# Cross-attention, decayed causal self-attention and a soft mixture of experts

A Trainium2 kernel in raw Bass, and a series of changes to it. Each change is traced through the code, then its result is given.

The kernel is written as one instruction stream per engine, and the streams are ordered against each other by counted semaphores. The tensor engine multiplies operands split into a float16 high and low part. The scalar engine makes the high parts, squares, roots and exponentials, and the vector engine makes most of the low parts, the layer-norm statistics and the maxima. In the mixture stage the engines loop over `GROUPS` = 8 groups (batch by block of 512 slots): logits are kept in `L`, dispatch weights go to `disp_16`, and `slot_products` multiplies them with the token rows in `xn_nat`. Instructions of one engine that depend on each other are also ordered by semaphores, such as `dve_step` in `link`, while `std_ready`, `xn_hi` and `xn_lo` order one engine behind another.

## The inputs

The reference program's inputs, by name, type and shape:

~~~text
x: float32 [2, 512, 512]
ctx_1024: float32 [2, 8192, 512]
_lenS2: int32 [2]
L0_xattn_W: float32 [512, 512]
L0_xattn_b: float32 [512]
L0_attn_W_attn: float32 [512, 1536]
L0_attn_W_proj: float32 [512, 512]
L0_ffn_norm_gamma: float32 [512]
L0_ffn_slot_norm_gamma: float32 [512]
L0_ffn_slot_embeds: float32 [8, 256, 512]
L0_ffn_w1: float32 [8, 512, 2048]
L0_ffn_b1: float32 [8, 2048]
L0_ffn_w2: float32 [8, 2048, 512]
L0_ffn_b2: float32 [8, 512]
~~~

## The kernel

This version passes the check below. Parts that the changes do not touch are left out, as marked.

~~~python
from contextlib import ExitStack
import concourse.bass as bass
from concourse import mybir
ALU = mybir.AluOpType
ACT = mybir.ActivationFunctionType
AX = mybir.AxisListType
F32 = mybir.dt.float32
F16 = mybir.dt.float16
BF16 = mybir.dt.bfloat16
I32 = mybir.dt.int32
P = 128
D = 512
DC = D // P
B = 2
NQ = 512
QT = NQ // P
T = B * QT
NK = 8192
KT = NK // P
CT = 4
KC = KT // CT
H = 16
HD = D // H
E = 8
ES = 256
M = E * ES
HID = 2048
HC = HID // 512
MC = M // 512
UP = 32.0
DOWN = 1.0 / (UP * UP)
EXP_UP = 7.0
NEG = -1e13
EPS = 1e-5
MASKED = -1e30
C_ID = 0
C_ONE = C_ID + P
C_SET = C_ONE + P
C_QPOS = C_SET
C_KPOS = C_QPOS + NQ
C_DECAY = C_SET
C_CAUSAL = C_DECAY + QT * P
C_END = C_CAUSAL + P
N_CTX = B * 2 * KC
N_WO, N_WQ, N_WK, N_WV, N_WP = range(N_CTX, N_CTX + 5)
N_EXP = N_CTX + 5
GROUPS = B * MC
COMBINED = [[], []] + [[c] for c in range(MC)] + [[c, c + 1] for c in range(MC, GROUPS, 2)]
SMALL = 8
def products_after(n):
    if isinstance(n, int) and n >= N_CTX:
        if n < N_EXP:
            return 4 * N_CTX + SMALL * (n + 1 - N_CTX)
        return 4 * N_CTX + SMALL * 5 + 4 * (n + 1 - N_EXP)
    return 4 * n + 4
def program(nc, x, ctx_stream, square_stream, expert_stream, lens, xattn_b, gamma, slot_gamma,
            slot_embeds, b1, b2, consts, out):
    with ExitStack() as ctx:
        def sb(name, shape, dt):
            return ctx.enter_context(nc.sbuf_tensor(name, shape, dt))
        def sem(name):
            return ctx.enter_context(nc.semaphore(name))
        def dram(name, shape, dt):
            return nc.dram_tensor(name, shape, dt, kind="Internal").ap()
        psum = ctx.enter_context(nc.psum_tensor("psum", [P, 8, 512], F32))
        S = sb("S", [P, KT, 512], F32)
        A = sb("A", [P, 16, 512], F32)
# ... lines 68 to 106 left out
        def view(buf, at, n, dt, *dims):
            v = buf[:, at:at + n, :].rearrange("p a b -> p (a b)")
            if dt != F32:
                v = v.bitcast(dt)
            names = "abc"[:len(dims)]
            if len(dims) > 1:
                v = v.rearrange(f"p ({' '.join(names)}) -> p {' '.join(names)}", **dict(zip(names, dims)))
            return v
        def flat(v):
            return v.rearrange("p a n -> p (a n)")
        NH = B * H
# ... lines 118 to 130 left out
        NB = QT * (QT + 1) // 2 * P
# ... lines 132 to 137 left out
        L = view(S, 32, 16, F32, MC, QT, 512)
# ... lines 139 to 155 left out
        comb_dram = dram("comb_dram", [E, P, 2, B, 2, NQ], F16)
        raw_loaded = [sem(f"raw_loaded{u}") for u in range(2)]
        split_hi = sem("split_hi")
        split_lo = sem("split_lo")
        products = sem("products")
        const_loaded = sem("const_loaded")
        x_loaded = [sem(f"x_loaded{b}") for b in range(B)]
        dve_step = sem("dve_step")
        setup_done = sem("setup_done")
        var_ready = sem("var_ready")
        std_ready = sem("std_ready")
        squares_ready = sem("squares_ready")
        z_ready = sem("z_ready")
        rows_ready = sem("rows_ready")
        sn_factors = sem("sn_factors")
        sn_scaled = sem("sn_scaled")
        sn_ready = sem("sn_ready")
        turned = sem("turned")
        turned_hi = sem("turned_hi")
# ... lines 175 to 248 left out
        TURN_X, TURN_O, TURN_HN, TURN_Y = (range(T * i, T * (i + 1)) for i in range(4))
        late = ([("sn", t) for t in range(QT)] + [("xn", t) for t in range(QT)]
                + [("sn", t) for t in range(QT, M // P)] + [("xn", t) for t in range(QT, T)])
        TURN_SN = [4 * T + late.index(("sn", t)) for t in range(M // P)]
        TURN_XN = [4 * T + late.index(("xn", t)) for t in range(T)]
        TURN_BANK = [n % 4 for n in range(5 * T)] + [2 + n % 2 for n in range(len(late) - T)]
        def beside(g):
            tiles = range(QT * (g + 1), QT * (g + 2))
            return ("sn", tiles) if g + 1 < MC else ("xn", range(QT, T)) if g + 1 == MC else ("", range(0))
        ROWS_X, ROWS_HN, ROWS_XN = 0, T, 2 * T
        SCORE_BANKS = [(0, [(0, 0), (2, P)]), (1, [(1, 0)]), (2, [(3, 0)])]
        SCORE_COL = {q: n for n, q in enumerate([0, 2, 1, 3])}
        TURN_BANKS = [(3, [(0, 0)]), (4, [(1, 0), (3, 3 * P)]), (5, [(2, 0)])]
        BLOCK_AT = {0: 0, 1: 512, 3: 512 + 3 * P, 2: 1024}
        PROB_AT = {q: q * (q + 1) // 2 * P for q in range(QT)}
        STACKED = 16 * B * (P // HD) ** 2
        N_CHUNKS = N_EXP + 2 * E * HC
# ... lines 266 to 268 left out
            def load(u, src):
                sp.dma_start(raw[:, u, :], src).then_inc(raw_loaded[u], 16)
# ... lines 271 to 317 left out
            def load_expert(e, u, what):
                if what == "slots":
                    sp.dma_start(e_slots[u].rearrange("p a b n -> p (a b n)"),
                                 slots_dram[bass.ds(e, 1)].rearrange("e p a c b s -> p (e a c b s)")
                                 ).then_inc(e_slots_in[u], 16)
                else:
                    sp.dma_start(e_comb[u].rearrange("p a b n -> p (a b n)"),
                                 comb_dram[bass.ds(e, 1)].rearrange("e p a b m n -> p (e a b m n)")
                                 ).then_inc(e_comb_in[u], 16)
            def store_combine(g):
                b, mc = divmod(g, MC)
                sp.wait_ge(comb_lo, 4 * (g + 1))
                for part in range(2):
                    sp.dma_start(comb_dram[2 * mc:2 * mc + 2, :, part, b, :, :].rearrange("e p m n -> p e (m n)"),
                                 comb_16[part].rearrange("p (e m) n -> p e (m n)", e=2)).then_inc(comb_moved, 16)
            def store_slots(g):
                b, mc = divmod(g, MC)
                sp.wait_ge(slot_lo, g + 1)
                for e in range(2 * mc, 2 * mc + 2):
                    for part in range(2):
                        sp.dma_start(slots_dram[e, :, part, :, b, :],
                                     slots_16[:, part, :, (e % 2) * ES:(e % 2 + 1) * ES]
                                     ).then_inc(slot_moved if e else first_moved, 16)
# ... lines 341 to 412 left out
        def _(act):
            def hi_part(pair, u):
                n = 2 * pair + u
                act.wait_ge(raw_loaded[u], 16 * pair + 16)
                if not (isinstance(n, int) and n < 2):
                    act.wait_ge(products, products_after(n - 2))
                nc.scalar.activation(flat(whi[:, u, :, :]), raw[:, u, :], ACT.Copy, scale=UP).then_inc(split_hi, 1)
            roots = [0]
            def square_root(b):
                cols = slice(QT * b, QT * (b + 1))
                roots[0] += 1
                act.wait_ge(var_ready, roots[0])
                nc.scalar.activation(std[:, cols], var_eps[:, cols], ACT.Sqrt).then_inc(std_ready, 1)
            def turn_hi(order, tiles, dst, scale):
                for t in tiles:
                    act.wait_ge(turned, order[t] + 1)
                    nc.scalar.activation(dst[:, :, t * P:(t + 1) * P],
                                         psum[:, TURN_BANK[order[t]], :].rearrange("p (c n) -> p c n", c=DC),
                                         ACT.Copy, scale=scale).then_inc(turned_hi, 1)
# ... lines 432 to 436 left out
            for b in range(B):
# ... lines 438 to 444 left out
                def probabilities(i, u):
# ... lines 446 to 453 left out
                    act.nop(nofuse=True)
                    nc.scalar.activation(pp[u][0], s, ACT.Copy).then_inc(p_hi, 1)
                start += KC // 2
                nc.scalar.activation(table[:, b:b + 1], exp_up[:, 0:1], ACT.Exp)
                if b:
                    act.wait_ge(products, products_after(N_CTX // B - 1))
                for k in range(CT):
# ... lines 461 to 467 left out
                    else:
                        last.then_inc(exp_done, 1)
                        act.wait_ge(exp_done, KC * b + 1)
                    nc.scalar.activation(pp[0][0][:, k, :], S[:, k, :], ACT.Copy).then_inc(
                        tile_hi if k < CT - 1 else p_hi, 1)
                hi_part(start, 1)
# ... lines 474 to 486 left out
            turn_hi(TURN_HN, range(0, QT), tT[0], UP)
            def qkv_high(n, t, dst):
                act.wait_ge(products, products_after(n - 1) + t + 1)
                src = psum[:, 4 + t % 4, :]
                if len(dst.shape) == 3:
                    src = src.rearrange("p (h d) -> p h d", h=H)
                nc.scalar.activation(dst, src, ACT.Copy, scale=1.0 / UP).then_inc(qkv_hi, 1)
            for w, n in enumerate((N_WQ, N_WK)):
                for t in range(T):
# ... lines 496 to 518 left out
            def head_high(g, u):
                act.wait_ge(head_decayed, g + 1)
                if not (isinstance(g, int) and g < 2):
                    act.wait_ge(head_y, g - 1)
                nc.scalar.activation(prob_16[u][0], prob_t[u], ACT.Copy).then_inc(head_hi, 1)
            act.wait_ge(q_stacked, STACKED)
            act.wait_ge(k_stacked, STACKED)
# ... lines 526 to 538 left out
            n_squares = [0]
            def squares(tiles, first):
                for n, rows in enumerate(tiles):
                    n_squares[0] += 1
                    nc.scalar.activation(bcast[:, :], rows, ACT.Square,
                                         accum_out=sq_sum[:, first + n:first + n + 1]).then_inc(squares_ready, 1)
                    act.wait_ge(squares_ready, n_squares[0])
                cols = slice(first, first + len(tiles))
                nc.scalar.activation(sq_root[:, cols], sq_sum[:, cols], ACT.Sqrt).then_inc(std_ready, 1)
            def scale_slots(tiles):
                for t in tiles:
                    rows = se_nat[t // 8][:, t % 8, :]
                    nc.scalar.activation(rows, rows, ACT.Copy, scale=sq_rec[:, T + t:T + t + 1]).then_inc(sn_scaled, 1)
            def token_squares(b):
                square_root(b)
                act.wait_ge(z_ready, QT * (b + 1))
                squares([nat[:, t, :] for t in range(QT * b, QT * (b + 1))], QT * b)
            act.wait_ge(se_loaded, 32)
            squares([se_nat[t // 8][:, t % 8, :] for t in range(M // P)], T)
            act.wait_ge(sn_factors, 1)
            scale_slots(range(0, 4))
            token_squares(0)
            scale_slots(range(4, 8))
            turn_hi(TURN_SN, range(0, QT), snT[0], UP)
            scale_slots(range(8, 12))
            turn_hi(TURN_XN, range(0, QT), tT[0], UP)
            token_squares(1)
            scale_slots(range(12, M // P))
            def turn_hi_beside(kind, tiles):
                if kind == "sn":
                    turn_hi(TURN_SN, tiles, snT[0], UP)
                elif kind == "xn":
                    turn_hi(TURN_XN, tiles, tT[0], UP)
            def disp_high(g):
                act.wait_ge(disp_shift, g + 1)
                nc.scalar.activation(disp, disp, ACT.Exp, bias=exp_up[:, 0:1]).then_inc(disp_exp, 1)
                act.wait_ge(disp_exp, g + 1)
                if g >= 2:
                    act.wait_ge(slot_mm, 4 * (g - 1))
                nc.scalar.activation(disp_16[g % 2][0], disp, ACT.Copy).then_inc(disp_hi, 1)
            def combine_exp(g):
                b, mc = divmod(g, MC)
# ... lines 581 to 588 left out
            def combine_high(g):
                if g:
                    act.wait_ge(comb_moved, 32 * g)
                for m in range(4):
                    act.wait_ge(comb_turned, 4 * g + m + 1)
                    nc.scalar.activation(comb_16[0][:, m, :], psum[:, 2 + m % 2, :], ACT.Copy).then_inc(comb_hi, 1)
            def slots_high(g):
                act.wait_ge(slot_kept, 4 * g + 4)
                if g:
                    act.wait_ge(first_moved, 32 * ((g - 1) // MC + 1))
                    act.wait_ge(slot_moved, 64 * g - 32 * ((g - 1) // MC + 1))
                nc.scalar.activation(slots_16[:, 0, :, :], slots, ACT.Copy).then_inc(slot_hi, 1)
            def keep_logits(g, rows):
                b, mc = divmod(g, MC)
                if b:
                    act.wait_ge(disp_shift, g - MC + 1)
                    act.wait_ge(comb_exp, g - MC + 1)
                for q in rows:
                    act.wait_ge(logit_mm, QT * g + q + 1)
                    nc.scalar.activation(L[:, mc, q, :], psum[:, q % 2, :], ACT.Copy,
                                         scale=DOWN).then_inc(logit_kept, 1)
            for g in range(-2, GROUPS):
                combined = COMBINED[g] if g >= 0 else []
                for c in combined[:1]:
                    combine_exp(c)
                if g + 2 < GROUPS:
                    kind, tiles = beside(g + 2)
                    keep_logits(g + 2, range(0, 1))
                    turn_hi_beside(kind, tiles[0:2])
                    keep_logits(g + 2, range(1, 2))
                    turn_hi_beside(kind, tiles[2:4])
                if g >= 1:
                    slots_high(g - 1)
                if g + 2 < GROUPS:
                    keep_logits(g + 2, range(2, QT))
                if g == -1:
                    for t in range(T):
                        act.wait_ge(rows_ready, ROWS_XN + t + 1)
                        nc.scalar.activation(xn_nat[0][:, t, :], nat[:, t, :], ACT.Copy, scale=UP).then_inc(xn_hi, 1)
                if 0 <= g + 1 < GROUPS:
                    disp_high(g + 1)
                for c in combined[:1]:
                    combine_high(c)
                for c in combined[1:]:
                    combine_exp(c)
                    combine_high(c)
            slots_high(GROUPS - 1)
            def chunk_high(e, s):
                n = N_EXP + s
                act.wait_ge(raw_loaded[n % 2], 16 * (4 * e + n // 2 + 1))
                act.wait_ge(products, products_after(N_EXP - 1) + 4 * (8 * e + s - 1))
                nc.scalar.activation(flat(whi[:, n % 2, :, :]), raw[:, n % 2, :], ACT.Copy, scale=UP).then_inc(split_hi, 1)
            def hidden(e, hc, s):
                q = HC * e + hc
                first = isinstance(q, int) and q == 0
                if not first:
                    act.wait_ge(hid_lo, q)
                for k in range(CT):
                    act.wait_ge(products, products_after(N_EXP - 1) + 4 * (8 * e + s) + k + 1)
                    act.nop(nofuse=True)
                    nc.scalar.activation(hid[:, k, :], psum[:, k, :], ACT.Gelu,
                                         bias=b1_cols[:, bass.ds(CT * q + k, 1)], scale=DOWN).then_inc(hid_done, 1)
                act.wait_ge(hid_done, CT * q + CT)
                nc.scalar.activation(hid_16[hc % 2][0], hid, ACT.Copy, scale=UP).then_inc(hid_hi, 1)
            def out_high(e):
                act.wait_ge(eo_kept, 4 * e + 4)
                if not (isinstance(e, int) and e == 0):
                    act.wait_ge(comb_mm, T * e)
                nc.scalar.activation(eo_16[0], eo, ACT.Copy).then_inc(eo_hi, 1)
            def expert(e, first=False, last=False):
                chunk_high(e, 2)
# ... lines 660 to 669 left out
                if not last:
                    chunk_high(e, 8)
                    hidden(e + 1, 0, -1)
                    chunk_high(e, 9)
            act.wait_ge(comb_moved, 32 * GROUPS)
            chunk_high(0, 1)
            act.wait_ge(bias_loaded, 32)
# ... lines 677 to 683 left out
        def _(dve):
            steps = [0]
            def link(ins):
                steps[0] += 1
                ins.then_inc(dve_step, 1)
                dve.wait_ge(dve_step, steps[0])
            def lo_part(pair, u):
                dve.wait_ge(split_hi, 2 * pair + u + 1)
                nc.vector.scalar_tensor_tensor(flat(wlo[:, u, :, :]), raw[:, u, :], UP, flat(whi[:, u, :, :]),
                                               ALU.mult, ALU.subtract).then_inc(split_lo, 1)
            roots = [0]
            def statistics(src, t):
                return nc.vector.bn_stats(bn6[:, t, :], src[:, t % QT, :])
            def layernorm(dst, src, b, last, done):
                link(last)
                tiles = range(QT * b, QT * (b + 1))
                cols = slice(QT * b, QT * (b + 1))
                for t in tiles:
                    last = nc.vector.bn_aggr(mean_var[:, t, :], bn6[:, t, :])
                link(last)
                nc.vector.tensor_scalar(var_eps[:, cols], mean_var[:, cols, 1], EPS, None, ALU.add).then_inc(var_ready, 1)
                roots[0] += 1
                dve.wait_ge(std_ready, roots[0])
                link(nc.vector.reciprocal(rstd[:, cols], std[:, cols]))
                for t in tiles:
                    nc.vector.tensor_scalar(dst[:, t % QT, :], src[:, t % QT, :], mean_var[:, t, 0:1], rstd[:, t:t + 1],
                                            ALU.subtract, ALU.mult).then_inc(done, 1)
            def turn_lo(order, tiles, dst, hi, scale):
                for t in tiles:
                    dve.wait_ge(turned_hi, order[t] + 1)
                    nc.vector.scalar_tensor_tensor(
                        dst[:, :, t * P:(t + 1) * P],
                        psum[:, TURN_BANK[order[t]], :].rearrange("p (c n) -> p c n", c=DC), scale,
                        hi[:, :, t * P:(t + 1) * P], ALU.mult, ALU.subtract).then_inc(turned_lo, 1)
            def diagonals():
                return nc.vector.tensor_tensor(diag[:, :, :], ident.unsqueeze(1).broadcast_to([P, 4, P]),
                                               col[:, :].unsqueeze(2).broadcast_to([P, 4, P]), ALU.mult)
            def layernorm_x(b):
                dve.wait_ge(x_loaded[b], 16)
                for t in range(QT * b, QT * (b + 1)):
                    last = statistics(x_nat[b], t)
                layernorm(x_nat[b], x_nat[b], b, last, rows_ready)
            nc.vector.memset(exp_up[:, :], EXP_UP).then_inc(setup_done, 1)
            layernorm_x(0)
            lo_part(0, 0)
            turn_lo(TURN_X, range(0, QT), qT[1], qT[0], UP)
            dve.wait_ge(const_loaded, 32)
            nc.vector.tensor_copy(ident16[:, :], ident).then_inc(setup_done, 1)
            nc.vector.memset(one16[:, :], 1.0).then_inc(setup_done, 1)
            link(nc.vector.tensor_copy(lens_f[:, :], lens_i[:, :]))
            layernorm_x(1)
            for b in range(B):
# ... lines 736 to 741 left out
                def keep_scores(i, u, k):
                    tile = CT * (2 * i + u - 2 * KC * b) + k
                    dve.wait_ge(products, 4 * (2 * i + u) + k + 1)
                    nc.vector.scalar_tensor_tensor(
                        flat(S[:, bass.ds(tile, 1), :]), qneg[:, :],
                        kmask[:, bass.ds(tile, 1)], psum[:, k, :], ALU.mult, ALU.add).then_inc(scores_kept, 1)
                def keep_maximum(i, u, k):
                    tile = CT * (2 * i + u - 2 * KC * b) + k
                    dve.wait_ge(scores_kept, KT * b + tile + 1)
                    dve.wait_ge(max_kept, (KT + 1) * b + tile + 1)
                    nc.vector.tensor_tensor(run_max[:, :], run_max[:, :], flat(S[:, bass.ds(tile, 1), :]),
                                            ALU.max).then_inc(max_kept, 1)
# ... lines 754 to 769 left out
                for k in range(CT):
                    nc.vector.tensor_tensor(S[:, k, :], S[:, k, :], bcast[:, :], ALU.subtract).then_inc(
                        tile_shifted if k < CT - 1 else shifted, 1)
                for k in range(CT):
# ... lines 774 to 777 left out
                    nc.vector.tensor_tensor(pp[0][1][:, k, :], S[:, k, :], pp[0][0][:, k, :],
                                            ALU.subtract).then_inc(tile_lo if k < CT - 1 else p_lo, 1)
                def shift(i, u):
                    s = S[:, bass.ds(CT * (2 * i + u - KC * (2 * b + 1)), CT), :]
                    nc.vector.tensor_tensor(s, s, bcast[:, :].unsqueeze(1).broadcast_to([P, CT, 512]),
                                            ALU.subtract).then_inc(shifted, 1)
                def p_low(i, u):
                    j = 2 * i + u - KC * (2 * b + 1)
                    dve.wait_ge(p_hi, KC * b + j + 1)
                    nc.vector.tensor_tensor(pp[u][1], S[:, bass.ds(CT * j, CT), :], pp[u][0],
                                            ALU.subtract).then_inc(p_lo, 1)
                last = (b + 1) * N_CTX // 4
                start = last - KC // 2
# ... lines 791 to 811 left out
                for q in range(QT):
                    nc.vector.tensor_scalar(S[:, KT - QT + q, :], psum[:, 4 + q, :], rcol[:, q:q + 1], 1.0 / UP,
                                            ALU.mult, ALU.mult).then_inc(o_ready, 1)
            turn_lo(TURN_O, range(T), tT[1], tT[0], UP)
            dve.wait_ge(phase2_loaded, 16 * 4)
            nc.vector.tensor_copy(causal16[:, :], cst[:, C_CAUSAL:C_CAUSAL + P]).then_inc(setup_done, 1)
            link(nc.vector.tensor_tensor(resid, resid, qneg[:, :].unsqueeze(1).broadcast_to([P, T, 512]), ALU.add))
            lo_part(N_WQ // 2, N_WQ % 2)
            def keep_projection(n, tiles):
                for t in tiles:
                    dve.wait_ge(products, products_after(n - 1) + t + 1)
                    nc.vector.scalar_tensor_tensor(resid[:, t, :], psum[:, 4 + t % 4, :], DOWN, resid[:, t, :],
                                                   ALU.mult, ALU.add).then_inc(proj_kept, 1)
                    dve.wait_ge(proj_kept, (T if n == N_WP else 0) + t + 1)
                    b = t // QT
                    last = statistics(resid[:, QT * b:QT * (b + 1), :], t)
                return last
            def layernorm_residual(b, last, done):
                layernorm(*(rows[:, QT * b:QT * (b + 1), :] for rows in (nat, resid)), b, last, done)
            for b in range(B):
                layernorm_residual(b, keep_projection(N_WO, range(QT * b, QT * (b + 1))), rows_ready)
            turn_lo(TURN_HN, range(0, QT), tT[1], tT[0], UP)
            def qkv_low(w, t, dst, hi):
                dve.wait_ge(qkv_hi, T * w + t + 1)
                src = psum[:, 4 + t % 4, :]
                if len(dst.shape) == 3:
                    src = src.rearrange("p (h d) -> p h d", h=H)
                nc.vector.scalar_tensor_tensor(dst, src, 1.0 / UP, hi, ALU.mult, ALU.subtract).then_inc(qkv_lo, 1)
            for w, n in enumerate((N_WQ, N_WK)):
                for t in range(T):
# ... lines 842 to 852 left out
            def head_maxima(g, u):
                for n, (bank, tiles) in enumerate(SCORE_BANKS):
# ... lines 855 to 863 left out
                    nc.vector.tensor_scalar(head_bias[:, u, cols], head_max[:, u, cols], -DOWN / HD ** 0.5, EXP_UP,
                                            ALU.mult, ALU.add).then_inc(head_maxed, 1)
            def head_decay(g, u):
                dve.wait_ge(head_turned, g + 1)
# ... lines 868 to 875 left out
            def head_reciprocal(g, u):
                if not isinstance(g, int) or g >= 2:
                    dve.wait_ge(head_kept, g - 1)
                nc.vector.reciprocal(head_rec[:, u, :], head_sum[:, u, :]).then_inc(head_rec_ready, 1)
            def head_keep(g, u):
                dve.wait_ge(head_rec_ready, g + 1)
                dve.wait_ge(head_y, g + 1)
                nc.vector.scalar_tensor_tensor(
                    y_nat[:, :, bass.ds(g, 1), :].rearrange("p q a d -> p (q a) d"),
                    psum[:, 6 + u, 0:QT * HD].rearrange("p (q d) -> p q d", q=QT), 1.0 / UP,
                    head_rec[:, u, :].unsqueeze(2).broadcast_to([P, QT, HD]), ALU.mult, ALU.mult).then_inc(head_kept, 1)
            head_maxima(0, 0)
            for g in range(4):
# ... lines 889 to 907 left out
            lo_part(N_EXP // 2, N_EXP % 2)
            def rms_factors(cols):
                roots[0] += 1
                dve.wait_ge(std_ready, roots[0])
                link(nc.vector.tensor_scalar(sq_root[:, cols], sq_root[:, cols], 1e-12, None, ALU.max))
                link(nc.vector.reciprocal(sq_rec[:, cols], sq_root[:, cols]))
                return nc.vector.tensor_scalar(sq_rec[:, cols], sq_rec[:, cols], D ** 0.5, None, ALU.mult)
            def rms_tokens(b):
                tiles = range(QT * b, QT * (b + 1))
                link(rms_factors(slice(QT * b, QT * (b + 1))))
                for t in tiles:
                    nc.vector.scalar_tensor_tensor(nat[:, t, :], nat[:, t, :], sq_rec[:, t:t + 1],
                                                   run_max[:, :], ALU.mult, ALU.mult).then_inc(rows_ready, 1)
            rms_factors(slice(T, T + M // P)).then_inc(sn_factors, 1)
            layernorm_residual(0, keep_projection(N_WP, range(0, QT)), z_ready)
            keep_projection(N_WP, range(QT, QT + 1))
            rms_tokens(0)
            keep_projection(N_WP, range(QT + 1, T - 2))
            turn_lo(TURN_SN, range(0, QT), snT[1], snT[0], UP)
            last = keep_projection(N_WP, range(T - 2, T))
            turn_lo(TURN_XN, range(0, QT), tT[1], tT[0], UP)
            layernorm_residual(1, last, z_ready)
            rms_tokens(1)
            def turn_lo_beside(kind, tiles):
                if kind == "sn":
                    turn_lo(TURN_SN, tiles, snT[1], snT[0], UP)
                elif kind == "xn":
                    turn_lo(TURN_XN, tiles, tT[1], tT[0], UP)
            def disp_low(g):
                dve.wait_ge(disp_hi, g + 1)
                nc.vector.tensor_tensor(disp_16[g % 2][1], disp, disp_16[g % 2][0], ALU.subtract).then_inc(disp_lo, 1)
            def disp_maxima(g):
                mc = g % MC
                nc.vector.tensor_reduce(bcast[:, :], L[:, mc, :, :].rearrange("p q n -> p n q"),
                                        AX.X, ALU.max).then_inc(cmax_ready, 1)
                if g + 1 < GROUPS:
                    turn_lo_beside(*beside(g + 1))
                dve.wait_ge(max_mm, 2 * g + 1)
                link(nc.vector.tensor_reduce(col[:, :], psum[:, 4, :].rearrange("p (a n) -> p a n", a=4),
                                             AX.X, ALU.max))
                diagonals().then_inc(max_diag, 1)
            def row_maxima(g):
                b, mc = divmod(g, MC)
                dve.wait_ge(logit_kept, QT * (g + 1))
                link(nc.vector.tensor_reduce(row_part[:, mc, :], L[:, mc, :, :], AX.X, ALU.max))
                if mc == MC - 1:
                    link(nc.vector.tensor_reduce(row_max[:, :], row_part[:, :, :].rearrange("p m q -> p q m"),
                                                 AX.X, ALU.max))
                    nc.vector.tensor_scalar(row_bias[:, b, :], row_max[:, :], -1.0, EXP_UP, ALU.mult,
                                            ALU.add).then_inc(row_biased, 1)
            def disp_subtract(g):
                mc = g % MC
                if g:
                    dve.wait_ge(disp_lo, g)
                dve.wait_ge(max_mm, 2 * g + 2)
                nc.vector.tensor_tensor(disp, L[:, mc, :, :],
                                        psum[:, 5, :].unsqueeze(1).broadcast_to([P, QT, 512]),
                                        ALU.subtract).then_inc(disp_shift, 1)
            def disp_sums(g):
                dve.wait_ge(sum_mm, 2 * g + 1)
                link(nc.vector.reciprocal(col[:, :], psum[:, 4, 0:8].rearrange("p (a n) -> p a n", n=2)[:, :, 0]))
                diagonals().then_inc(sum_diag, 1)
                dve.wait_ge(sum_mm, 2 * g + 2)
                link(nc.vector.tensor_copy(qneg[:, :], psum[:, 5, :]))
                if g:
                    dve.wait_ge(slot_lo, g)
            def keep_slots(g, c):
                dve.wait_ge(slot_mm, 4 * g + c + 1)
                nc.vector.tensor_tensor(slots[:, c, :], psum[:, 6 + c % 2, :], qneg[:, :],
                                        ALU.mult).then_inc(slot_kept, 1)
            def combine_low(g):
                for m in range(4):
                    dve.wait_ge(comb_hi, 4 * g + m + 1)
                    nc.vector.tensor_tensor(comb_16[1][:, m, :], psum[:, 2 + m % 2, :], comb_16[0][:, m, :],
                                            ALU.subtract).then_inc(comb_lo, 1)
            turn_lo_beside(*beside(0))
            for g in range(-1, GROUPS):
                if g + 1 < GROUPS:
                    dve.wait_ge(logit_kept, QT * (g + 2))
                    disp_maxima(g + 1)
                    if (g + 1) % MC < MC - 1:
                        row_maxima(g + 1)
                    disp_subtract(g + 1)
                if g < 0:
                    disp_low(g + 1)
                    for t in range(T):
                        dve.wait_ge(xn_hi, t + 1)
                        nc.vector.scalar_tensor_tensor(xn_nat[1][:, t, :], nat[:, t, :], UP, xn_nat[0][:, t, :],
                                                       ALU.mult, ALU.subtract).then_inc(xn_lo, 1)
                    continue
                disp_sums(g)
                keep_slots(g, 0)
                keep_slots(g, 1)
                for c in COMBINED[g][:1]:
                    combine_low(c)
                keep_slots(g, 2)
                if g + 1 < GROUPS:
                    disp_low(g + 1)
                keep_slots(g, 3)
                if (g + 2) % MC == MC - 1:
                    row_maxima(g + 2)
                for c in COMBINED[g][1:]:
                    combine_low(c)
            dve.wait_ge(comb_exp, GROUPS)
            link(nc.vector.tensor_reduce(row_rec[:, :], row_sum[:, :, :, :].rearrange("p b q m -> p (b q) m"),
                                         AX.X, ALU.add))
            link(nc.vector.reciprocal(row_rec[:, :], row_rec[:, :]))
            link(nc.vector.tensor_scalar(row_rec[:, :], row_rec[:, :], 1.0 / UP, None, ALU.mult))
            def chunk_low(e, s):
                n = N_EXP + s
                dve.wait_ge(split_hi, 8 * e + n + 1)
                nc.vector.scalar_tensor_tensor(flat(wlo[:, n % 2, :, :]), raw[:, n % 2, :], UP,
                                               flat(whi[:, n % 2, :, :]), ALU.mult, ALU.subtract).then_inc(split_lo, 1)
            def hidden_low(e, hc):
                dve.wait_ge(hid_hi, HC * e + hc + 1)
                nc.vector.scalar_tensor_tensor(hid_16[hc % 2][1], hid, UP, hid_16[hc % 2][0],
                                               ALU.mult, ALU.subtract).then_inc(hid_lo, 1)
            def keep_out(e):
                for r in range(4):
                    dve.wait_ge(products, products_after(N_EXP - 1) + 4 * (8 * e + (8 if not isinstance(e, int) or e < E - 1 else 7) + 1))
                    nc.vector.scalar_tensor_tensor(eo[:, r, :], psum[:, 4 + r, :], 1.0 / UP,
                                                   flat(b2_rows[:, bass.ds(e, 1), :]), ALU.mult, ALU.add).then_inc(eo_kept, 1)
            def out_low(e):
                dve.wait_ge(eo_hi, e + 1)
                nc.vector.tensor_tensor(eo_16[1], eo, eo_16[0], ALU.subtract).then_inc(eo_lo, 1)
            def keep_combined(e):
                for t in range(T):
                    dve.wait_ge(comb_mm, T * e + t + 1)
                    nc.vector.scalar_tensor_tensor(resid[:, t, :], psum[:, t % 4, :], row_rec[:, t:t + 1],
                                                   resid[:, t, :], ALU.mult, ALU.add).then_inc(comb_kept, 1)
            def expert(e, first=False, last=False):
                if not first:
# ... lines 1040 to 1069 left out
        def _(pe):
            def product(out_, lhs, rhs, start, stop):
                nc.tensor.matmul(out_, lhs[0], rhs[0], start=start, stop=False)
                nc.tensor.matmul(out_, lhs[0], rhs[1], start=False, stop=False)
                return nc.tensor.matmul(out_, lhs[1], rhs[0], start=False, stop=stop)
            def turn(order, tiles, src):
                for t in tiles:
                    n = order[t]
                    if order is TURN_SN:
                        pe.wait_ge(sn_ready, t + 1)
                    elif order in (TURN_X, TURN_HN, TURN_XN):
                        first = {id(TURN_X): ROWS_X, id(TURN_HN): ROWS_HN, id(TURN_XN): ROWS_XN}[id(order)]
                        pe.wait_ge(rows_ready, first + t + 1)
                    before = [m for m in range(n) if TURN_BANK[m] == TURN_BANK[n]]
                    if before:
                        pe.wait_ge(turned_lo, before[-1] + 1)
                    for c in range(DC):
                        last = nc.tensor.transpose(psum[:, TURN_BANK[n], c * P:(c + 1) * P], src(t, c), ident)
                    last.then_inc(turned, 1)
            def rows_of(buf):
                return lambda t, c: buf[:, t, c * P:(c + 1) * P]
# ... lines 1091 to 1159 left out
            def project(n, order, tiles):
                pe.wait_ge(split_lo, n + 1)
                for t in tiles:
                    pe.wait_ge(turned_lo, order[t] + 1)
                    if t >= 4:
                        pe.wait_ge(proj_kept, (T if n == N_WP else 0) + t - 3)
                    for c in range(DC):
                        last = product(psum[:, 4 + t % 4, :], [x_[:, c, t * P:(t + 1) * P] for x_ in tT],
                                       [x_[:, c, :] for x_ in w[n % 2]], c == 0, c == DC - 1)
                    last.then_inc(products, 1)
# ... lines 1170 to 1252 left out
            turn(TURN_Y, range(T), lambda t, c: y_nat[:, t % QT, H * (t // QT) + 4 * c:H * (t // QT) + 4 * c + 4, :].rearrange(
                "p h d -> p (h d)"))
            def turn_sn(tiles):
                turn(TURN_SN, tiles, lambda t, c: se_nat[t // 8][:, t % 8, c * P:(c + 1) * P])
            def turn_beside(kind, tiles):
                if kind == "sn":
                    turn_sn(tiles)
                elif kind == "xn":
                    turn(TURN_XN, tiles, rows_of(nat))
            project(N_WP, TURN_Y, range(0, T - 2))
            turn_sn(range(0, QT))
            project(N_WP, TURN_Y, range(T - 2, T))
            turn(TURN_XN, range(0, QT), rows_of(nat))
            def turn_maxima(g):
                pe.wait_ge(cmax_ready, g + 1)
                for m in range(4):
                    last = nc.tensor.transpose(psum[:, 4, m * P:(m + 1) * P], bcast[:, m * P:(m + 1) * P], ident)
                last.then_inc(max_mm, 1)
            def spread_maxima(g):
                pe.wait_ge(max_diag, g + 1)
                nc.tensor.matmul(psum[:, 5, :], ones, diag[:, :, :].rearrange("p a n -> p (a n)"),
                                 start=True, stop=True).then_inc(max_mm, 1)
            def logits(g, rows):
                b, mc = divmod(g, MC)
                pe.wait_ge(turned_lo, max(TURN_SN[QT * mc + QT - 1] if b == 0 else 0, TURN_XN[QT * b + QT - 1]) + 1)
# ... lines 1278 to 1285 left out
            def dispatch_sums(g):
                pe.wait_ge(disp_lo, g + 1)
                for m in range(4):
                    for q in range(QT):
                        for part in range(2):
                            last = nc.tensor.matmul(psum[:, 4, 2 * m:2 * m + 2],
                                                    disp_16[g % 2][part][:, q, m * P:(m + 1) * P], one16[:, :],
                                                    start=q + part == 0, stop=q + part == QT)
                last.then_inc(sum_mm, 1)
            def spread_sums(g):
                pe.wait_ge(sum_diag, g + 1)
                if g + 1 < GROUPS:
                    pe.wait_ge(disp_shift, g + 2)
                nc.tensor.matmul(psum[:, 5, :], ones, diag[:, :, :].rearrange("p a n -> p (a n)"),
                                 start=True, stop=True).then_inc(sum_mm, 1)
            def slot_products(g, c):
                b = g // MC
                if 4 * g + c >= 2:
                    pe.wait_ge(slot_kept, 4 * g + c - 1)
                for q in range(QT):
                    last = product(psum[:, 6 + c % 2, :], [x_[:, QT * b + q, c * P:(c + 1) * P] for x_ in xn_nat],
                                   [x_[:, q, :] for x_ in disp_16[g % 2]], q == 0, q == QT - 1)
                last.then_inc(slot_mm, 1)
# ... lines 1309 to 1318 left out
            for g in range(-2, GROUPS):
# ... lines 1320 to 1324 left out
                    turn_beside(kind, tiles[2:4])
                if 0 <= g + 1 < GROUPS:
                    turn_maxima(g + 1)
                if g + 2 < GROUPS:
                    logits(g + 2, range(2, QT))
                if 0 <= g + 1 < GROUPS:
                    spread_maxima(g + 1)
                if g < 0:
                    continue
                pe.wait_ge(xn_lo, T)
                dispatch_sums(g)
                slot_products(g, 0)
                spread_sums(g)
                slot_products(g, 1)
                for c in COMBINED[g][:1]:
                    turn_combine(c)
                slot_products(g, 2)
                slot_products(g, 3)
                for c in COMBINED[g][1:]:
# ... lines 1344 to 1397 left out
            pe.wait_ge(e_slots_in[0], 16)
            pe.wait_ge(comb_lo, 4 * GROUPS)
            first_products(0, 0, 0, 0)
            pe.wait_ge(slot_kept, 4 * GROUPS)
            expert(0, 0, 1, first=True)
            with pe.Fori(0, E // 2 - 1) as i:
# ... lines 1404 to 1408 left out
def kernel(**inputs):
# ... lines 1410 to 1413 left out
    def cut(m, inner):
        return m.reshape(-1, P, inner).transpose(1, 0, 2).reshape(P, -1)
# ... lines 1416 to 1428 left out
    def first(e, hc):
        return cut(w1[e][:, 512 * hc:512 * (hc + 1)], 512)
    def second(e, hc):
        return cut(w2[e][512 * hc:512 * (hc + 1), :], 512)
# ... lines 1433 to 1461 left out
    handles = {k: nc.dram_tensor(f"in_{k}", v.shape, mybir.dt.from_np(v.dtype), kind="ExternalInput").ap()
               for k, v in arrays.items()}
    out = nc.dram_tensor("out", a["x"].shape, F32, kind="ExternalOutput").ap()
# ... lines 1465 to 1468 left out
~~~

## The check

Each version is built for the chip and then run in the instruction-level simulator with its race detector on. The run must end, and the outputs must be finite and agree with the reference within bounds. A version can fail by a data race (a PSUM bank conflict among them), a semaphore race, a deadlock, NaN or inf, wrong values, a read of memory that it has not written, or a refusal by the build. The simulator fills memory that was never written with NaN and refuses most reads of bytes that still belong to an earlier tile.

## Change 1, to the kernel above

~~~diff
--- before.py
+++ after.py
@@ -545,25 +545,30 @@
                     act.wait_ge(squares_ready, n_squares[0])
                 cols = slice(first, first + len(tiles))
                 nc.scalar.activation(sq_root[:, cols], sq_sum[:, cols], ACT.Sqrt).then_inc(std_ready, 1)
-            def scale_slots(tiles):
-                for t in tiles:
-                    rows = se_nat[t // 8][:, t % 8, :]
-                    nc.scalar.activation(rows, rows, ACT.Copy, scale=sq_rec[:, T + t:T + t + 1]).then_inc(sn_scaled, 1)
             def token_squares(b):
                 square_root(b)
                 act.wait_ge(z_ready, QT * (b + 1))
                 squares([nat[:, t, :] for t in range(QT * b, QT * (b + 1))], QT * b)
+            def slot_squares(i):
+                squares([se_nat[t // 8][:, t % 8, :] for t in range(4 * i, 4 * i + 4)], T + 4 * i)
+            def scale_slots(i):
+                act.wait_ge(sn_factors, i + 1)
+                for t in range(4 * i, 4 * i + 4):
+                    rows = se_nat[t // 8][:, t % 8, :]
+                    nc.scalar.activation(rows, rows, ACT.Copy, scale=sq_rec[:, T + t:T + t + 1]).then_inc(sn_scaled, 1)
             act.wait_ge(se_loaded, 32)
-            squares([se_nat[t // 8][:, t % 8, :] for t in range(M // P)], T)
-            act.wait_ge(sn_factors, 1)
-            scale_slots(range(0, 4))
+            slot_squares(0)
+            slot_squares(1)
+            scale_slots(0)
+            slot_squares(2)
             token_squares(0)
-            scale_slots(range(4, 8))
+            scale_slots(1)
+            slot_squares(3)
             turn_hi(TURN_SN, range(0, QT), snT[0], UP)
-            scale_slots(range(8, 12))
+            scale_slots(2)
             turn_hi(TURN_XN, range(0, QT), tT[0], UP)
             token_squares(1)
-            scale_slots(range(12, M // P))
+            scale_slots(3)
             def turn_hi_beside(kind, tiles):
                 if kind == "sn":
                     turn_hi(TURN_SN, tiles, snT[0], UP)
@@ -621,12 +626,12 @@
                     slots_high(g - 1)
                 if g + 2 < GROUPS:
                     keep_logits(g + 2, range(2, QT))
+                if 0 <= g + 1 < GROUPS:
+                    disp_high(g + 1)
                 if g == -1:
                     for t in range(T):
                         act.wait_ge(rows_ready, ROWS_XN + t + 1)
                         nc.scalar.activation(xn_nat[0][:, t, :], nat[:, t, :], ACT.Copy, scale=UP).then_inc(xn_hi, 1)
-                if 0 <= g + 1 < GROUPS:
-                    disp_high(g + 1)
                 for c in combined[:1]:
                     combine_high(c)
                 for c in combined[1:]:
@@ -918,13 +923,21 @@
                 for t in tiles:
                     nc.vector.scalar_tensor_tensor(nat[:, t, :], nat[:, t, :], sq_rec[:, t:t + 1],
                                                    run_max[:, :], ALU.mult, ALU.mult).then_inc(rows_ready, 1)
-            rms_factors(slice(T, T + M // P)).then_inc(sn_factors, 1)
-            layernorm_residual(0, keep_projection(N_WP, range(0, QT)), z_ready)
-            keep_projection(N_WP, range(QT, QT + 1))
+            def slot_factors(i):
+                rms_factors(slice(T + 4 * i, T + 4 * i + 4)).then_inc(sn_factors, 1)
+            keep_projection(N_WP, range(0, 2))
+            slot_factors(0)
+            keep_projection(N_WP, range(2, 3))
+            slot_factors(1)
+            last = keep_projection(N_WP, range(3, 4))
+            slot_factors(2)
+            layernorm_residual(0, last, z_ready)
+            keep_projection(N_WP, range(4, 5))
             rms_tokens(0)
-            keep_projection(N_WP, range(QT + 1, T - 2))
+            keep_projection(N_WP, range(5, 6))
+            slot_factors(3)
             turn_lo(TURN_SN, range(0, QT), snT[1], snT[0], UP)
-            last = keep_projection(N_WP, range(T - 2, T))
+            last = keep_projection(N_WP, range(6, 8))
             turn_lo(TURN_XN, range(0, QT), tT[1], tT[0], UP)
             layernorm_residual(1, last, z_ready)
             rms_tokens(1)
@@ -936,6 +949,11 @@
             def disp_low(g):
                 dve.wait_ge(disp_hi, g + 1)
                 nc.vector.tensor_tensor(disp_16[g % 2][1], disp, disp_16[g % 2][0], ALU.subtract).then_inc(disp_lo, 1)
+            def tokens_low(b):
+                for t in range(QT * b, QT * (b + 1)):
+                    dve.wait_ge(xn_hi, t + 1)
+                    nc.vector.scalar_tensor_tensor(xn_nat[1][:, t, :], nat[:, t, :], UP, xn_nat[0][:, t, :],
+                                                   ALU.mult, ALU.subtract).then_inc(xn_lo, 1)
             def disp_maxima(g):
                 mc = g % MC
                 nc.vector.tensor_reduce(bcast[:, :], L[:, mc, :, :].rearrange("p q n -> p n q"),
@@ -985,15 +1003,13 @@
                 if g + 1 < GROUPS:
                     dve.wait_ge(logit_kept, QT * (g + 2))
                     disp_maxima(g + 1)
+                    if g == 0:
+                        tokens_low(0)
                     if (g + 1) % MC < MC - 1:
                         row_maxima(g + 1)
                     disp_subtract(g + 1)
                 if g < 0:
                     disp_low(g + 1)
-                    for t in range(T):
-                        dve.wait_ge(xn_hi, t + 1)
-                        nc.vector.scalar_tensor_tensor(xn_nat[1][:, t, :], nat[:, t, :], UP, xn_nat[0][:, t, :],
-                                                       ALU.mult, ALU.subtract).then_inc(xn_lo, 1)
                     continue
                 disp_sums(g)
                 keep_slots(g, 0)
@@ -1003,6 +1019,8 @@
                 keep_slots(g, 2)
                 if g + 1 < GROUPS:
                     disp_low(g + 1)
+                if g == 0:
+                    tokens_low(1)
                 keep_slots(g, 3)
                 if (g + 2) % MC == MC - 1:
                     row_maxima(g + 2)
@@ -1331,7 +1349,7 @@
                     spread_maxima(g + 1)
                 if g < 0:
                     continue
-                pe.wait_ge(xn_lo, T)
+                pe.wait_ge(xn_lo, QT * (g // MC + 1))
                 dispatch_sums(g)
                 slot_products(g, 0)
                 spread_sums(g)
~~~

The change splits slot-row squares, factors and scaling into four groups of four tiles between projection steps, runs `disp_high` before the `xn_hi` loop, and halves the `xn_lo` work by batch. Two things are to be checked: whether every `dve_step` value `link` awaits in `slot_factors` implies that the linked instruction has finished, and whether `std_ready` increments come in the order `rms_factors` and `layernorm` count them.

`slot_factors(2)` stands between `last = keep_projection(N_WP, range(3, 4))` and `layernorm_residual(0, last, z_ready)`. The `bn_stats` of tile 3 is already queued when `link(last)`, inside `layernorm`, adds `ins.then_inc(dve_step, 1)` to it. Let `steps[0]` be n when `slot_factors(2)` begins. Its first `link`, on the `ALU.max` into `sq_root`, awaits n + 1. In queue order the increments past n belong to that `bn_stats` and then to the `ALU.max`, so the `bn_stats` alone satisfies n + 1. The reciprocal may read its four `sq_root` columns with the `ALU.max` unfinished.

The Trainium skill's page "VectorE: DVE Perf Modes" states that the flush between Vector instructions does not make a same-engine read-after-write safe and that a semaphore does.

On `std_ready` the scalar engine increments for slot groups 0, 1, 2, `square_root(0)`, token batch 0, group 3, `square_root(1)`, batch 1. The vector engine awaits 5 to 12 in that order, so this place holds. The read of `sq_root` is a data race.

Verdict: it fails with a data race.

Result: the version failed with a data race.

~~~text
RaceCondition: Single-core race (core 0)
READ(sq_root) without proper synchronization with prior op WRITE(sq_root) which is DVE instruction #981, but this READ is only synchronized with DVE instructions through #980.
Prior Instruction I-3249 : DVE TensorScalarPtr wait:S[std_ready]>=7 out=[dt.float32@sq_root_set+16:[[24, 128], [1, 4]]] in=[dt.float32@sq_root_set+16:[[24, 128], [1, 4]], 0.000000000001] op0=AluOpType.max reverse0=False op1=AluOpType.bypass reverse1=False apply_transpose=False is_tensor_scalar_addr=False is_scalar_tensor_tensor=False is_tensor_tensor_scan=False negate_second_output=False  update:S[dve_step]++1
Current Instruction I-3251 : DVE Reciprocal wait:S[dve_step]>=29 out=[dt.float32@sq_rec_set+16:[[24, 128], [1, 4]]] in=[dt.float32@sq_root_set+16:[[24, 128], [1, 4]]]  update:S[dve_step]++1
~~~

## Change 2, to the kernel above

~~~diff
--- before.py
+++ after.py
@@ -1259,9 +1259,9 @@
                     turn_sn(tiles)
                 elif kind == "xn":
                     turn(TURN_XN, tiles, rows_of(nat))
-            project(N_WP, TURN_Y, range(0, T - 2))
+            project(N_WP, TURN_Y, range(0, T - 1))
             turn_sn(range(0, QT))
-            project(N_WP, TURN_Y, range(T - 2, T))
+            project(N_WP, TURN_Y, range(T - 1, T))
             turn(TURN_XN, range(0, QT), rows_of(nat))
             def turn_maxima(g):
                 pe.wait_ge(cmax_ready, g + 1)
@@ -1331,7 +1331,7 @@
                     spread_maxima(g + 1)
                 if g < 0:
                     continue
-                pe.wait_ge(xn_lo, T)
+                pe.wait_ge(xn_lo, QT * (g // MC + 1))
                 dispatch_sums(g)
                 slot_products(g, 0)
                 spread_sums(g)
~~~

The change makes the tensor engine project tile `T - 2` before `turn_sn` instead of after it, and replaces its wait for all of `xn_lo` with a per-batch count. Two things are to be checked: whether the waits for that tile are met without work that the vector engine does only after `turn_lo(TURN_SN, ...)`, and whether `QT * (g // MC + 1)` covers every `xn_nat[1]` row that `slot_products` reads.

Tile `T - 2` is 6. `project` makes it await `turned_lo` at `TURN_Y[6] + 1` = 31 and `proj_kept` at 8 + 6 - 3 = 11. The eleventh `proj_kept` comes from tile 2 in `keep_projection(N_WP, range(0, QT))`, ahead of `turn_lo(TURN_SN, ...)`, whose own `turned_lo` increments are numbers 33 to 36. Neither wait needs them. The product goes to bank 6, which tile 2 has left, while `turn_sn` uses banks 0 to 3, and `products` still rises in tile order.

`slot_products(g, c)` reads rows `QT * b + q` with `b = g // MC`: rows 0 to 3 under an awaited count of 4, rows 4 to 7 under 8. The vector engine writes `xn_nat[1]` by rising `t`, one `xn_lo` per row. Ahead of the first such wait stands `spread_maxima(1)` with `max_diag` at 2. That increment comes from `disp_maxima(1)`, queued behind all eight low parts, and the skill's PSUM page calls the VectorE queue strict FIFO. Every row is written before it is read.

Verdict: it passes the check.

Result: the version passed the check.

## Change 3, to the kernel above

This one passes the check and is taken as given; a later change starts from it.

~~~diff
--- before.py
+++ after.py
@@ -621,12 +621,12 @@
                     slots_high(g - 1)
                 if g + 2 < GROUPS:
                     keep_logits(g + 2, range(2, QT))
+                if 0 <= g + 1 < GROUPS:
+                    disp_high(g + 1)
                 if g == -1:
                     for t in range(T):
                         act.wait_ge(rows_ready, ROWS_XN + t + 1)
                         nc.scalar.activation(xn_nat[0][:, t, :], nat[:, t, :], ACT.Copy, scale=UP).then_inc(xn_hi, 1)
-                if 0 <= g + 1 < GROUPS:
-                    disp_high(g + 1)
                 for c in combined[:1]:
                     combine_high(c)
                 for c in combined[1:]:
@@ -936,6 +936,11 @@
             def disp_low(g):
                 dve.wait_ge(disp_hi, g + 1)
                 nc.vector.tensor_tensor(disp_16[g % 2][1], disp, disp_16[g % 2][0], ALU.subtract).then_inc(disp_lo, 1)
+            def tokens_low(b):
+                for t in range(QT * b, QT * (b + 1)):
+                    dve.wait_ge(xn_hi, t + 1)
+                    nc.vector.scalar_tensor_tensor(xn_nat[1][:, t, :], nat[:, t, :], UP, xn_nat[0][:, t, :],
+                                                   ALU.mult, ALU.subtract).then_inc(xn_lo, 1)
             def disp_maxima(g):
                 mc = g % MC
                 nc.vector.tensor_reduce(bcast[:, :], L[:, mc, :, :].rearrange("p q n -> p n q"),
@@ -985,15 +990,13 @@
                 if g + 1 < GROUPS:
                     dve.wait_ge(logit_kept, QT * (g + 2))
                     disp_maxima(g + 1)
+                    if g == 0:
+                        tokens_low(0)
                     if (g + 1) % MC < MC - 1:
                         row_maxima(g + 1)
                     disp_subtract(g + 1)
                 if g < 0:
                     disp_low(g + 1)
-                    for t in range(T):
-                        dve.wait_ge(xn_hi, t + 1)
-                        nc.vector.scalar_tensor_tensor(xn_nat[1][:, t, :], nat[:, t, :], UP, xn_nat[0][:, t, :],
-                                                       ALU.mult, ALU.subtract).then_inc(xn_lo, 1)
                     continue
                 disp_sums(g)
                 keep_slots(g, 0)
@@ -1003,6 +1006,8 @@
                 keep_slots(g, 2)
                 if g + 1 < GROUPS:
                     disp_low(g + 1)
+                if g == 0:
+                    tokens_low(1)
                 keep_slots(g, 3)
                 if (g + 2) % MC == MC - 1:
                     row_maxima(g + 2)
@@ -1331,7 +1336,7 @@
                     spread_maxima(g + 1)
                 if g < 0:
                     continue
-                pe.wait_ge(xn_lo, T)
+                pe.wait_ge(xn_lo, QT * (g // MC + 1))
                 dispatch_sums(g)
                 slot_products(g, 0)
                 spread_sums(g)
~~~

## Change 4, on top of change 3

~~~diff
--- before.py
+++ after.py
@@ -162,6 +162,7 @@
         x_loaded = [sem(f"x_loaded{b}") for b in range(B)]
         dve_step = sem("dve_step")
         setup_done = sem("setup_done")
+        stats_ready = sem("stats_ready")
         var_ready = sem("var_ready")
         std_ready = sem("std_ready")
         squares_ready = sem("squares_ready")
@@ -545,25 +546,30 @@
                     act.wait_ge(squares_ready, n_squares[0])
                 cols = slice(first, first + len(tiles))
                 nc.scalar.activation(sq_root[:, cols], sq_sum[:, cols], ACT.Sqrt).then_inc(std_ready, 1)
-            def scale_slots(tiles):
-                for t in tiles:
-                    rows = se_nat[t // 8][:, t % 8, :]
-                    nc.scalar.activation(rows, rows, ACT.Copy, scale=sq_rec[:, T + t:T + t + 1]).then_inc(sn_scaled, 1)
             def token_squares(b):
                 square_root(b)
                 act.wait_ge(z_ready, QT * (b + 1))
                 squares([nat[:, t, :] for t in range(QT * b, QT * (b + 1))], QT * b)
+            def slot_squares(i):
+                squares([se_nat[t // 8][:, t % 8, :] for t in range(4 * i, 4 * i + 4)], T + 4 * i)
+            def scale_slots(i):
+                act.wait_ge(sn_factors, i + 1)
+                for t in range(4 * i, 4 * i + 4):
+                    rows = se_nat[t // 8][:, t % 8, :]
+                    nc.scalar.activation(rows, rows, ACT.Copy, scale=sq_rec[:, T + t:T + t + 1]).then_inc(sn_scaled, 1)
             act.wait_ge(se_loaded, 32)
-            squares([se_nat[t // 8][:, t % 8, :] for t in range(M // P)], T)
-            act.wait_ge(sn_factors, 1)
-            scale_slots(range(0, 4))
+            slot_squares(0)
+            slot_squares(1)
+            scale_slots(0)
+            slot_squares(2)
             token_squares(0)
-            scale_slots(range(4, 8))
+            scale_slots(1)
+            slot_squares(3)
             turn_hi(TURN_SN, range(0, QT), snT[0], UP)
-            scale_slots(range(8, 12))
+            scale_slots(2)
             turn_hi(TURN_XN, range(0, QT), tT[0], UP)
             token_squares(1)
-            scale_slots(range(12, M // P))
+            scale_slots(3)
             def turn_hi_beside(kind, tiles):
                 if kind == "sn":
                     turn_hi(TURN_SN, tiles, snT[0], UP)
@@ -692,10 +698,12 @@
                 nc.vector.scalar_tensor_tensor(flat(wlo[:, u, :, :]), raw[:, u, :], UP, flat(whi[:, u, :, :]),
                                                ALU.mult, ALU.subtract).then_inc(split_lo, 1)
             roots = [0]
+            n_statistics = [0]
             def statistics(src, t):
-                return nc.vector.bn_stats(bn6[:, t, :], src[:, t % QT, :])
-            def layernorm(dst, src, b, last, done):
-                link(last)
+                n_statistics[0] += 1
+                nc.vector.bn_stats(bn6[:, t, :], src[:, t % QT, :]).then_inc(stats_ready, 1)
+            def layernorm(dst, src, b, done):
+                dve.wait_ge(stats_ready, n_statistics[0])
                 tiles = range(QT * b, QT * (b + 1))
                 cols = slice(QT * b, QT * (b + 1))
                 for t in tiles:
@@ -721,8 +729,8 @@
             def layernorm_x(b):
                 dve.wait_ge(x_loaded[b], 16)
                 for t in range(QT * b, QT * (b + 1)):
-                    last = statistics(x_nat[b], t)
-                layernorm(x_nat[b], x_nat[b], b, last, rows_ready)
+                    statistics(x_nat[b], t)
+                layernorm(x_nat[b], x_nat[b], b, rows_ready)
             nc.vector.memset(exp_up[:, :], EXP_UP).then_inc(setup_done, 1)
             layernorm_x(0)
             lo_part(0, 0)
@@ -824,12 +832,12 @@
                                                    ALU.mult, ALU.add).then_inc(proj_kept, 1)
                     dve.wait_ge(proj_kept, (T if n == N_WP else 0) + t + 1)
                     b = t // QT
-                    last = statistics(resid[:, QT * b:QT * (b + 1), :], t)
-                return last
-            def layernorm_residual(b, last, done):
-                layernorm(*(rows[:, QT * b:QT * (b + 1), :] for rows in (nat, resid)), b, last, done)
+                    statistics(resid[:, QT * b:QT * (b + 1), :], t)
+            def layernorm_residual(b, done):
+                layernorm(*(rows[:, QT * b:QT * (b + 1), :] for rows in (nat, resid)), b, done)
             for b in range(B):
-                layernorm_residual(b, keep_projection(N_WO, range(QT * b, QT * (b + 1))), rows_ready)
+                keep_projection(N_WO, range(QT * b, QT * (b + 1)))
+                layernorm_residual(b, rows_ready)
             turn_lo(TURN_HN, range(0, QT), tT[1], tT[0], UP)
             def qkv_low(w, t, dst, hi):
                 dve.wait_ge(qkv_hi, T * w + t + 1)
@@ -918,15 +926,23 @@
                 for t in tiles:
                     nc.vector.scalar_tensor_tensor(nat[:, t, :], nat[:, t, :], sq_rec[:, t:t + 1],
                                                    run_max[:, :], ALU.mult, ALU.mult).then_inc(rows_ready, 1)
-            rms_factors(slice(T, T + M // P)).then_inc(sn_factors, 1)
-            layernorm_residual(0, keep_projection(N_WP, range(0, QT)), z_ready)
-            keep_projection(N_WP, range(QT, QT + 1))
+            def slot_factors(i):
+                rms_factors(slice(T + 4 * i, T + 4 * i + 4)).then_inc(sn_factors, 1)
+            keep_projection(N_WP, range(0, 2))
+            slot_factors(0)
+            keep_projection(N_WP, range(2, 3))
+            slot_factors(1)
+            keep_projection(N_WP, range(3, 4))
+            slot_factors(2)
+            layernorm_residual(0, z_ready)
+            keep_projection(N_WP, range(4, 5))
             rms_tokens(0)
-            keep_projection(N_WP, range(QT + 1, T - 2))
+            keep_projection(N_WP, range(5, 6))
+            slot_factors(3)
             turn_lo(TURN_SN, range(0, QT), snT[1], snT[0], UP)
-            last = keep_projection(N_WP, range(T - 2, T))
+            keep_projection(N_WP, range(6, 8))
             turn_lo(TURN_XN, range(0, QT), tT[1], tT[0], UP)
-            layernorm_residual(1, last, z_ready)
+            layernorm_residual(1, z_ready)
             rms_tokens(1)
             def turn_lo_beside(kind, tiles):
                 if kind == "sn":
~~~

The change splits slot-row squares, factors and scaling into four groups between projection steps, and has `layernorm` wait for `bn_stats` through a counted `stats_ready` instead of `link(last)`. Two things are to be checked: whether `stats_ready` at `n_statistics[0]` covers every `bn6` tile that `bn_aggr` reads, and whether the scalar engine's `std_ready` increments come in the order in which `rms_factors` and `layernorm` count them.

`statistics` raises `n_statistics[0]` and gives each `bn_stats` one `stats_ready` increment. The six `layernorm` calls await 4, 8, 12, 16, 20 and 24, each the total of `bn_stats` queued so far. A count equal to the total needs all of them complete, so the four `bn6` tiles are written before `bn_aggr`. `slot_factors(2)` stands between tile 3's `bn_stats` and `layernorm_residual(0, z_ready)`, but it uses `dve_step`, where every printed `link` now awaits its own instruction at once.

The first four `layernorm` calls use `std_ready` 1 to 4. The scalar engine then increments for slot groups 0, 1, 2 (5 to 7), `square_root(0)` (8), token batch 0 (9), group 3 (10), `square_root(1)` (11) and batch 1 (12). The vector engine counts `slot_factors` 0 to 2, `layernorm_residual(0, z_ready)`, `rms_tokens(0)`, `slot_factors(3)`, `layernorm_residual(1, z_ready)`, `rms_tokens(1)`: the same order and columns.

`slot_squares(3)` stands behind `scale_slots(1)`, which needs only `sn_factors` 2, and `slot_factors(3)` supplies the 4 for `scale_slots(3)`. No circle forms.

Verdict: it passes the check.

Result: the version passed the check.

## Change 5, on top of change 4

~~~diff
--- before.py
+++ after.py
@@ -935,12 +935,11 @@
             keep_projection(N_WP, range(3, 4))
             slot_factors(2)
             layernorm_residual(0, z_ready)
-            keep_projection(N_WP, range(4, 5))
+            keep_projection(N_WP, range(4, 6))
             rms_tokens(0)
-            keep_projection(N_WP, range(5, 6))
-            slot_factors(3)
+            keep_projection(N_WP, range(6, T - 1))
             turn_lo(TURN_SN, range(0, QT), snT[1], snT[0], UP)
-            keep_projection(N_WP, range(6, 8))
+            keep_projection(N_WP, range(T - 1, T))
             turn_lo(TURN_XN, range(0, QT), tT[1], tT[0], UP)
             layernorm_residual(1, z_ready)
             rms_tokens(1)
~~~

The change regroups the last `keep_projection` calls around `rms_tokens(0)` and `turn_lo(TURN_SN, ...)`, and removes the `slot_factors(3)` call. Two things are to be checked: whether `sn_factors` reaches each count that `scale_slots` awaits with the matching `sq_rec` columns written, and whether each `std_ready` count awaited in `layernorm` and `rms_factors` corresponds to the square root whose result is read next.

`slot_factors` runs for groups 0, 1 and 2, so `sn_factors` receives three increments, with `sq_rec` columns 8 to 19. `scale_slots(3)` awaits 4 and uses columns 20 to 23, so it can never start. It stands behind `token_squares(1)` on the scalar engine.

The scalar `std_ready` order is that of the version it starts from: slot groups 5 to 7, `square_root(0)` 8, token batch 0 9, `slot_squares(3)` 10, `square_root(1)` 11, batch 1 12. The vector engine now awaits 10 in `layernorm_residual(1, z_ready)` and 11 in `rms_tokens(1)`. Count 10 is group 3's root, so `std` columns 4 to 7 may still hold an earlier `layernorm`'s values. Count 11 is `square_root(1)`, yet `rms_factors` next reads `sq_root` columns 4 to 7. `token_squares(1)` gives them their first value only after `z_ready` 8, four awaited Square passes and a Sqrt.

The eighth `z_ready` comes from the vector instruction just ahead of that `ALU.max`, which therefore reads unwritten memory while the scalar engine is still squaring, before it reaches `scale_slots(3)`.

Verdict: it reads memory that it has not written, or goes out of bounds.

Result: the version read memory that it had not written, or went out of bounds.

~~~text
RuntimeError: Attempt to read data for sbuf tensor sq_root (id: 42) accessed memory that's uninitialized
~~~
